# A change to a kernel

A Trainium2 kernel in raw Bass. Each change is traced through the code before it is run; then its result is given, and at the end why.

## The inputs

The reference program's inputs, by name, type and shape:

~~~text
x: float32 [4, 512, 128]
ctx_1024: float32 [4, 32, 128]
mask_BxS2_bk0: bool [4, 32]
mask_BxSxS2_if1: int32 [4, 512, 32]
g_xattn: float32 [4]
g_ffn: float32 [4]
L0_xattn_Wq: float32 [128, 128]
L0_xattn_bq: float32 [128]
L0_xattn_Wk: float32 [128, 128]
L0_xattn_bk: float32 [128]
L0_xattn_Wv: float32 [128, 128]
L0_xattn_bv: float32 [128]
L0_xattn_Wo: float32 [128, 128]
L0_xattn_bo: float32 [128]
L0_ffn_weight: float32 [128, 128]
L0_ffn_bias: float32 [128]
L0_ffn_delta_w: float32 [128, 4]
L0_ffn_delta_act: float32 [1]
L1_xattn_Wq: float32 [128, 128]
L1_xattn_bq: float32 [128]
L1_xattn_Wk: float32 [128, 128]
L1_xattn_bk: float32 [128]
L1_xattn_Wv: float32 [128, 128]
L1_xattn_bv: float32 [128]
L1_xattn_Wo: float32 [128, 128]
L1_xattn_bo: float32 [128]
L1_ffn_Wr: float32 [128, 8]
L1_ffn_br: float32 [8]
L1_ffn_W1: float32 [8, 128, 512]
L1_ffn_b1: float32 [8, 512]
L1_ffn_g1: float32 [8, 512]
L1_ffn_be1: float32 [8, 512]
L1_ffn_W2: float32 [8, 512, 128]
L1_ffn_b2: float32 [8, 128]
L1_ffn_g2: float32 [8, 128]
L1_ffn_be2: float32 [8, 128]
L2_xattn_ln1_g: float32 [128]
L2_xattn_ln1_b: float32 [128]
L2_xattn_ln2_g: float32 [128]
L2_xattn_ln2_b: float32 [128]
L2_xattn_Wq: float32 [128, 1024]
L2_xattn_Wkv: float32 [128, 2048]
L2_xattn_Wo: float32 [1024, 128]
L2_ffn_w_ln1: float32 [128]
L2_ffn_Wq: float32 [128, 1024]
L2_ffn_Wkva: float32 [128, 48]
L2_ffn_Wkvb: float32 [16, 512]
L2_ffn_Wo: float32 [1024, 128]
L2_ffn_w_ln2: float32 [128]
L2_ffn_Wgate: float32 [128, 8]
L2_ffn_expert_bias: float32 [8]
L2_ffn_Wg: float32 [8, 128, 64]
L2_ffn_Wu: float32 [8, 128, 64]
L2_ffn_Wd: float32 [8, 64, 128]
L2_ffn_sWg: float32 [1, 128, 64]
L2_ffn_sWu: float32 [1, 128, 64]
L2_ffn_sWd: float32 [1, 64, 128]
L3_xattn_rms_scale: float32 [128]
L3_xattn_q_w: float32 [4, 128, 32]
L3_xattn_kv_w: float32 [2, 1, 128, 32]
L3_xattn_out_w: float32 [4, 32, 128]
L3_ffn_gate_w: float32 [64, 128]
L3_ffn_gate_bias: float32 [64]
L3_ffn_eg_w: float32 [64, 64, 128]
L3_ffn_eu_w: float32 [64, 64, 128]
L3_ffn_ed_w: float32 [64, 128, 64]
L3_ffn_sg_w: float32 [128, 128]
L3_ffn_su_w: float32 [128, 128]
L3_ffn_sd_w: float32 [128, 128]
~~~

## The kernel

This version passes the check below. Parts that the changes do not touch are left out, as marked.

~~~python
import concourse.bass as bass
from concourse import mybir
from collections import namedtuple
from contextlib import ExitStack
from itertools import chain
import numpy as np
FP32 = mybir.dt.float32
BF16 = mybir.dt.bfloat16
I32 = mybir.dt.int32
ALU = mybir.AluOpType
ACT = mybir.ActivationFunctionType
AX = mybir.AxisListType
P = 128
B, S, D = 4, 512, 128
T = S // P
K = 32
NK2 = S + K
# ... lines 18 to 21 left out
H2, HD2 = 16, 64
PAIRS = H2 * HD2 // P
LAT, ROPE, NOPE = 16, 32, 32
# ... lines 25 to 38 left out
def flamingo_kernel(nc, a, at, early_at, out):
    with ExitStack() as ctx:
        sem_sets = ([], [])
        def sems(parity, names, behind=None):
            first = behind.end if behind else 0
# ... lines 44 to 50 left out
        def sb(name, shape, dt=FP32):
            return ctx.enter_context(nc.sbuf_tensor(name, shape, dt))
        psum = ctx.enter_context(nc.psum_tensor("psum", [P, 8 * 512], FP32))
        def bank(i, n=1):
            return psum[:, 512 * i:512 * (i + n)]
        def chained(eng, sem, start=0):
            count = [start]
            def link(instruction):
                count[0] += 1
                instruction.then_inc(sem, 1)
                eng.wait_ge(sem, count[0])
            return link
# ... lines 63 to 72 left out
        def resident(name, *shape):
            offset, rows = at[name]
# ... lines 75 to 78 left out
        def early(name, *shape):
            offset, rows = early_at[name]
            return part(region_b, offset, [rows, *shape])
        ident, causal, fold32 = resident("ident", P), resident("causal", P), resident("fold32", 32)
# ... lines 83 to 96 left out
        wq2, wkv2, wo2 = resident("wq2", H2 * HD2), resident("wkv2", 2 * H2 * HD2), resident("wo2", PAIRS, D)
# ... lines 98 to 161 left out
        xn = sb("xn", [P, T, D])
        xnt = sb("xnt", [P, S])
        big = part(region_c, 0, [P, T, 512])
        pt = sb("pt", [P, 2, 512])
        red = sb("red", [P, T * H1])
        red2 = sb("red2", [P, T * H1])
        qtt = part(region_b, 0, [P, PAIRS, S])
        turned_f = part(region_a, 0, [P, 4, T, S])
        krot = part(region_a, 4 * T * S, [P, S])
        ktt = part(region_a, 5 * H2 * HD2, [P, PAIRS, NK2])
        kvt = sb("kvt", [P, NK2 + K])
        vtok = part(region_a, 0, [P, 5, H2 * HD2])
        aot = part(region_c, 0, [P, PAIRS, S])
        rows2 = sb("rows2", [P, 3 * 2 * NK2])
        prob2 = part(rows2, 0, [P, 3, 2 * NK2])
        turned = sb("turned", [P, 2 * 2 * T * 256])
        turned2 = part(turned, 0, [P, 4, T, 256])
# ... lines 179 to 196 left out
        ctx2 = pt
        kctx = sb("kctx", [P, 2 * PAIRS, K])
        nmax = sb("nmax", [P, T * H2])
        psum_of = sb("psum_of", [P, T * H2])
        rinv = sb("rinv", [P, T * H2])
# ... lines 202 to 209 left out
        gsum = sb("gsum", [P, T])
# ... lines 211 to 226 left out
        set_m = record(stats=stats, mv=mv, rstd=rstd, rtmp=rtmp, rstd2=rstd2, xn=xn, xnt=xnt, m8=m8, lg=lg, lge=lge, comb=comb,
                       gsum=gsum)
        set_f = record(stats=sb("stats_f", [P, T, 6]), mv=sb("mv_f", [P, T, 2]), rstd=sb("rstd_f", [P, T]),
                       rtmp=sb("rtmp_f", [P, T]), rstd2=sb("rstd2_f", [P, T]), xn=xn_f, xnt=xnt_f, m8=sb("m8_f", [P, T, 8]),
                       lg=sb("lg_f", [P, T, 8]), lge=sb("lge_f", [P, T, 8]), comb=sb("comb_f", [P, T, 8]),
                       gsum=sb("gsum_f", [P, T]))
# ... lines 233 to 235 left out
        def over(ap, axis, shape):
            return ap.unsqueeze(axis).broadcast_to(shape)
# ... lines 238 to 273 left out
        def load_weights(sp, names, sem):
            lo, hi = at[names[0]][0], at[names[1]][0]
# ... lines 276 to 440 left out
        NORM = ("stat", "mv", "rstd", "xn", "xt", "xnt")
        LOADS = ("load0", "load1", "load2", "load3")
        def norm_stats(dve, s, src, w, n=0):
# ... lines 444 to 519 left out
        def front(s, b, bk):
# ... lines 521 to 672 left out
            def vector(dve):
# ... lines 674 to 699 left out
                mx, rs = red[:, 0:T], red2[:, 0:T]
# ... lines 701 to 740 left out
                nc.vector.tensor_tensor(acc_f, bk.rearrange("p (t d) -> p t d", t=T),
                                        over(fb0[:, :], 1, [P, T, D]), ALU.add).then_inc(s.taken, 1)
# ... lines 743 to 750 left out
                for n in range(T + 2):
                    if n < T:
                        yield 23 + n
                        dve.wait_ge(s.made, made[f"sc1_{n}"])
                        nc.vector.tensor_tensor(heads(n), bk.rearrange("p (g k) -> p g k", k=K),
                                                over(cap1[:, n, :], 1, [P, H1, K]), ALU.min).then_inc(s.taken, 1)
                        dve.wait_ge(s.taken, made[f"sc1_{n}"])
                        nc.vector.tensor_reduce(red[:, H1 * n:H1 * (n + 1)], heads(n), AX.X, ALU.max).then_inc(s.maxed, 1)
                    if n >= 2:
# ... lines 760 to 763 left out
                        nc.vector.reciprocal(red2[:, H1 * t:H1 * (t + 1)], red[:, H1 * t:H1 * (t + 1)]).then_inc(s.rsum, 1)
                for half in range(2):
                    yield 29 + 3 * half
                    rows = slice(2 * half, 2 * half + 2)
                    dve.wait_ge(s.made, made[f"v1_{half}"])
                    nc.vector.tensor_tensor(acc_f[:, rows, :], bk[:, 0:2 * D].rearrange("p (t d) -> p t d", t=2),
                                            over(bo1[:, :], 1, [P, 2, D]), ALU.add).then_inc(s.taken, 1)
# ... lines 771 to 773 left out
            def gpsimd(pool):
# ... lines 775 to 785 left out
                for dst, src in ((kblk1, kt1), (vblk1, vt1)):
                    nc.gpsimd.tensor_tensor(dst[:, :, :], over(src[:, :], 1, [P, H1, K]),
                                            over(hmask1[:, :], 2, [P, H1, K]), ALU.mult).then_inc(s.blk, 1)
                yield 7
                pool.wait_ge(s.kvx, 1)
                for dst, src in ((kblk3, kt3[:, 0, :]), (vblk3, vt3[:, :])):
                    nc.gpsimd.tensor_tensor(dst[:, :, :], over(src, 1, [P, H3, K]),
                                            over(hmask3[:, :], 2, [P, H3, K]), ALU.mult).then_inc(s.blk, 1)
# ... lines 794 to 799 left out
                for n in range(T + 2):
                    yield 23 + n
                    if n < T:
                        pool.wait_ge(s.maxed, n + 1)
                        nc.gpsimd.tensor_tensor(heads(n), heads(n), over(red[:, H1 * n:H1 * (n + 1)], 2, [P, H1, K]),
                                                ALU.subtract).then_inc(s.shifted, 1)
# ... lines 806 to 820 left out
        def moe_1(s, b, w):
# ... lines 822 to 827 left out
            def y_rows(e, t):
                lo = (D + 1) * (t % 2)
                return y_bank(e, t // 2)[:, lo:lo + D + 1]
            def sums(e):
                rows = psum[:, 512 * (3 + 2 * (e % 2)):512 * (5 + 2 * (e % 2))].rearrange("p (h c) -> p h c", h=2)
                return (rows[:, :, 0:2 * (D + 1)].rearrange("p h (t c) -> p h t c", c=D + 1)[:, :, :, D],
                        rows[:, :, 2 * (D + 1):2 * (D + 1) + 2])
            def four(ap):
# ... lines 836 to 873 left out
            def scalar(act):
                act.wait_ge(s.xt, 1)
                nc.scalar.activation(w.xnt[:, :], bank(1), ACT.Copy).then_inc(s.xnt, 1)
                act.wait_ge(s.gshift, 1)
                nc.scalar.activation(w.lge[:, :, 0:8], w.lge[:, :, 0:8], ACT.Exp).then_inc(s.gexp, 1)
                def relu_hidden(e, f):
# ... lines 880 to 882 left out
                    nc.scalar.activation(chunk(hid, e, f), up_bank(FC * e + f), ACT.Relu,
                                         bias=b1_t[:, f, e:e + 1]).then_inc(s.relu, 1)
# ... lines 885 to 890 left out
                for i in range(E8 + 2):
# ... lines 892 to 898 left out
                    if i == 0:
                        act.wait_ge(s.gt, 1)
                        nc.scalar.activation(gate_t, bank(6)[0:E8, :], ACT.Copy).then_inc(s.gts, 1)
# ... lines 902 to 988 left out
            def tensor(pe):
                transpose_tokens(pe, s, w.xn, bank(1))
                pe.wait_ge(s.xnt, 1)
                for t in range(T):
                    mm = nc.tensor.matmul(bank(5)[:, 8 * t:8 * t + 8], w.xnt[:, P * t:P * (t + 1)], wr1[:, :],
                                          start=True, stop=True)
                mm.then_inc(s.logits, 1)
                def gate_rows():
                    pe.wait_ge(s.comb, 1)
                    for t in range(T):
                        mm = nc.tensor.transpose(bank(6)[0:E8, P * t:P * (t + 1)], w.comb[:, t, 0:8], ident[:, :])
# ... lines 1000 to 1005 left out
                def up(e, f):
# ... lines 1007 to 1011 left out
                    nc.tensor.matmul(up_bank(k), w1[:, e, P * f:P * (f + 1)], w.xnt[:, :],
                                     start=True, stop=True).then_inc(s.h, 1)
                def down(e, half):
# ... lines 1015 to 1017 left out
                    if half == 0 and e == 1:
                        pe.wait_ge(s.be, 2)
                    for t in (2 * half, 2 * half + 1):
                        for f in range(FC):
                            nc.tensor.matmul(y_rows(e, t), hid[:, e % 2, S * f + P * t:S * f + P * (t + 1)],
                                             w2[:, FC * e + f, :], start=(f == 0), stop=(f == FC - 1))
                def squares(e):
                    pe.wait_ge(s.total, e + 1)
                    for t in range(T):
                        at_col = 2 * (D + 1) + t % 2
                        mm = nc.tensor.matmul(y_bank(e, t // 2)[:, at_col:at_col + 1],
                                              hsq[:, e % 2, P * t:P * (t + 1)], ones_col, start=True, stop=True)
                    mm.then_inc(s.y, 1)
                for i in range(E8 + 1):
                    if i < E8:
                        up(i, 0)
                        up(i, 1)
                    yield 4 * i
                    if i >= 1:
                        down(i - 1, 0)
                    if i == 0:
                        gate_rows()
                    yield 4 * i + 1
                    if i < E8:
                        up(i, 2)
                        up(i, 3)
                    yield 4 * i + 2
                    if i >= 1:
                        down(i - 1, 1)
# ... lines 1047 to 1079 stand in the diff
                def _(sp):
                    clear_set(sp, 1 - k % 2)
                @block.gpsimd
# ... lines 1083 to 1097 stand in the diff
                    pe.wait_ge(s.xnt, 1)
                    for n, (kind, c) in enumerate(jobs):
                        w = wq2 if kind == "q" else wkv2
                        if n >= 4:
                            pe.wait_ge(s.ev_act if kind == "q" else s.ev_dve, n // 2 - 1)
                        nc.tensor.matmul(bank(n % 4), w[:, P * c:P * (c + 1)], kvt[:, 0:S], start=True,
                                         stop=True).then_inc(s.pq, 1)
                    for c in range(PAIRS):
# ... lines 1106 to 1123 stand in the diff
                            pe.wait_ge(s.ex, 2 * (u - 1))
# ... lines 1125 to 1183 stand in the diff
                            mm = nc.tensor.matmul(bank(0)[:, P * t:P * (t + 1)], aot[:, g, P * t:P * (t + 1)],
                                                  wo2[:, g, :], start=(g == 0), stop=(g == PAIRS - 1))
                    mm.then_inc(s.y, 1)
                @block.scalar
                def _(act):
                    for lo in (S, NK2):
                        nc.scalar.activation(kvt[:, lo:lo + K], kvcs[:, b % 2, :], ACT.Copy)
                    act.wait_ge(s.xt, 1)
                    nc.scalar.activation(kvt[:, 0:S], bank(7), ACT.Identity, bias=lb2[:, 0:1],
                                         scale=lg2[:, 0:1]).then_inc(s.xnt, 1)
                    for c in range(PAIRS):
# ... lines 1195 to 1238 stand in the diff
                    norm_apply(dve, s, 2, w, w.rstd2, w.xn, s.xn, x)
                    for c in range(PAIRS):
                        dve.wait_ge(s.pq, 2 * c + 2)
                        nc.vector.tensor_copy(ktt[:, c, 0:S], bank((2 * c + 1) % 4)).then_inc(s.ev_dve, 1)
                    dve.wait_ge(s.pq, 2 * PAIRS + 1)
                    for j in range(2):
                        lo = 64 * j
# ... lines 1246 to 1279 stand in the diff
        ATTENTION_2F = (*NORM, "pq", "cosm", "sinm", "rot", "lat", "latv", "s", "mx", "ex", "ri", "pn", "ta", "tb", "ca", "cb",
                        "o", "on", "y", "y1")
        def attention_2f(k, b):
            s = sems(k % 2, ATTENTION_2F)
            x, w = xs[b % 3], set_m
            units = PAIRS * T
            LAG = 3
            groups = PAIRS // 2
            def keys(u):
                return P * (u % T + 1)
            def s_bank(u, j):
                return bank(2 * (u % 2) + j)
            def both_scores(u):
                return bank(2 * (u % 2), 2).rearrange("p (j k) -> p j k", j=2)[:, :, 0:keys(u)]
            def rows_of(u):
                return part(rows2, 2 * S * (u % 4), [P, 2, S]) if u % 4 < 3 else part(turned, 0, [P, 2, S])
            def turned_to(u, j):
                p, t = u // T, u % T
                return turned_f[:, 2 * (p % 2) + j, 0:t + 1, P * t:P * (t + 1)]
            def o_bank(p):
                return bank(6 + p // 2 % 2)
            with nc.Block() as block:
                @block.sync
                def _(sp):
                    clear_set(sp, 1 - k % 2)
                @block.gpsimd
                def _(pool):
                    norm_rstd(pool, s, w, LN_EPS)
# ... lines 1308 to 1311 left out
                    for n in range(PAIRS + 1):
                        pool.wait_ge(s.sinm, n + 1)
                        pool.wait_ge(s.cosm, n + 1)
                        dst = krot[:, :] if n == 0 else qtt[:, n - 1, :]
                        nc.gpsimd.tensor_tensor(dst, dst, pt[:, n % 2, :], ALU.add).then_inc(s.rot, 1)
                    for u in range(units):
                        pool.wait_ge(s.ri, u + 1)
                        rows = rows_of(u)[:, :, 0:keys(u)]
                        nc.gpsimd.tensor_tensor(rows, rows, over(rinv[:, 2 * u:2 * u + 2], 2, [P, 2, keys(u)]),
                                                ALU.mult).then_inc(s.pn, 1)
                @block.tensor
                def _(pe):
                    transpose_tokens(pe, s, xn, bank(7))
                    pe.wait_ge(s.xnt, 1)
                    for n in range(PAIRS + 1):
# ... lines 1327 to 1331 left out
                        for j, w in enumerate((wa, wb)):
                            mm = nc.tensor.matmul(bank(2 * (n % 2) + j), w[:, 2 * c:2 * c + 2, :].rearrange("p h k -> p (h k)"),
                                                  xnt[:, :], start=True, stop=True)
                        mm.then_inc(s.pq, 1)
                    for t in range(T):
                        mm = nc.tensor.matmul(bank(6)[:, LAT * t:LAT * (t + 1)], xnt[:, P * t:P * (t + 1)],
                                              mka[:, 0, 32:48], start=True, stop=True)
                    mm.then_inc(s.lat, 1)
                    pe.wait_ge(s.cosm, PAIRS + 1)
                    pe.wait_ge(s.sinm, PAIRS + 1)
                    pe.wait_ge(s.latv, 1)
                    def scores(u):
                        p, t, n = u // T, u % T, keys(u)
                        if u >= 2:
                            pe.wait_ge(s.ex, 2 * (u - 1))
                        if t == 0:
                            pe.wait_ge(s.rot, p + 2)
                        pieces = 1 if t == 0 else 2
                        for h in range(pieces):
                            cols = slice(n // pieces * h, n // pieces * (h + 1))
                            for j in range(2):
                                lo = 64 * j
                                nc.tensor.matmul(s_bank(u, j)[:, cols], qtt[lo:lo + 64, p, P * t:P * (t + 1)],
                                                 krot[lo:lo + 64, cols], start=(h == 0), stop=True, skip_group_check=True)
                        for j in range(2):
                            mm = nc.tensor.matmul(s_bank(u, j)[:, n - P:n], ident_h[:, :], causal_h[:, :],
                                                  start=False, stop=True, skip_group_check=True)
                        mm.then_inc(s.s, 1)
                    def turn(u, j):
                        pe.wait_ge(s.pn, u + 1)
                        if u >= 1:
                            pe.wait_ge(s.ca if j == 0 else s.cb, u)
                        for k in range(u % T + 1):
                            mm = nc.tensor.transpose(bank(4 + j)[:, P * k:P * (k + 1)], rows_of(u)[:, j, P * k:P * (k + 1)],
                                                     ident[:, :])
                        mm.then_inc(s.ta if j == 0 else s.tb, 1)
                    def values(p):
                        pe.wait_ge(s.ca, T * (p + 1))
                        pe.wait_ge(s.cb, T * (p + 1))
                        if p >= 4 and p % 2 == 0:
                            pe.wait_ge(s.on, p // 2 - 1)
                        for k in range(T):
                            for j in range(2):
                                lo = 2 * LAT * (2 * (p % 2) + j)
                                mm = nc.tensor.matmul(o_bank(p)[lo:lo + 2 * LAT, P * k:S], latv[:, k, :],
                                                      turned_f[:, 2 * (p % 2) + j, k, P * k:S],
                                                      start=(k == 0), stop=(k == T - 1), skip_group_check=True)
                        mm.then_inc(s.o, 1)
# ... lines 1380 to 1387 left out
                    pe.wait_ge(s.on, groups)
# ... lines 1389 to 1394 left out
                def _(act):
                    act.wait_ge(s.xt, 1)
                    nc.scalar.activation(xnt[:, :], bank(7), ACT.Copy).then_inc(s.xnt, 1)
                    act.wait_ge(s.lat, 1)
                    nc.scalar.activation(latv[:, :, 0:LAT], bank(6)[:, 0:LAT * T].rearrange("p (t l) -> p t l", l=LAT),
                                         ACT.Copy).then_inc(s.latv, 1)
                    def exps(u):
                        act.wait_ge(s.mx, u + 1)
                        if u >= 4:
                            act.wait_ge(s.ta, u - 3)
                            act.wait_ge(s.tb, u - 3)
                        for j in range(2):
                            nc.scalar.activation(rows_of(u)[:, j, 0:keys(u)], s_bank(u, j)[:, 0:keys(u)], ACT.Exp,
                                                 bias=nmax[:, 2 * u + j:2 * u + j + 1],
                                                 accum_out=psum_of[:, 2 * u + j:2 * u + j + 1]).then_inc(s.ex, 1)
                    def copy_first(u):
                        act.wait_ge(s.ta, u + 1)
                        if u >= 2 * T:
                            act.wait_ge(s.o, u // T - 1)
                        nc.scalar.activation(turned_to(u, 0), bank(4)[:, 0:keys(u)].rearrange("p (k q) -> p k q", q=P),
                                             ACT.Copy).then_inc(s.ca, 1)
                    def copy_heads(g):
                        act.wait_ge(s.o, 2 * (g + 1))
                        nc.scalar.activation(aot[:, g, :], bank(6 + g % 2), ACT.Copy).then_inc(s.on, 1)
# ... lines 1419 to 1426 left out
                def _(dve):
                    norm_stats(dve, s, x, w)
                    norm_apply(dve, s, 2, w, w.rstd2, w.xn, s.xn, x)
                    for n in range(PAIRS + 1):
                        dve.wait_ge(s.pq, n + 1)
                        dst = krot[:, :] if n == 0 else qtt[:, n - 1, :]
                        if n >= 2:
                            dve.wait_ge(s.rot, n - 1)
                        nc.vector.tensor_tensor(dst, bank(2 * (n % 2)), cos2[:, :], ALU.mult).then_inc(s.cosm, 1)
                        nc.vector.tensor_tensor(pt[:, n % 2, :], bank(2 * (n % 2) + 1), sin2[:, :], ALU.mult).then_inc(s.sinm, 1)
                    def row_max(u):
                        dve.wait_ge(s.s, u + 1)
                        nc.vector.tensor_reduce(nmax[:, 2 * u:2 * u + 2], both_scores(u), AX.X, ALU.max,
                                                negate=True).then_inc(s.mx, 1)
                    def reciprocals(u):
                        dve.wait_ge(s.ex, 2 * (u + 1))
                        nc.vector.reciprocal(rinv[:, 2 * u:2 * u + 2], psum_of[:, 2 * u:2 * u + 2]).then_inc(s.ri, 1)
                    def copy_second(u):
                        dve.wait_ge(s.tb, u + 1)
                        if u >= 2 * T:
                            dve.wait_ge(s.o, u // T - 1)
                        nc.vector.tensor_copy(turned_to(u, 1), bank(5)[:, 0:keys(u)].rearrange("p (k q) -> p k q", q=P)).then_inc(s.cb, 1)
# ... lines 1449 to 1470 left out
        def back(s, b, bk, bk_sum, w):
# ... lines 1472 to 1478 left out
            def rows(c):
# ... lines 1480 to 1483 left out
            def tensor(pe):
                def up(name, weights_of, c):
                    free_for(pe, name)
                    nc.tensor.matmul(bk[0:rows(c), :], weights_of, w.xnt[:, :], start=True, stop=True).then_inc(s.made, 1)
# ... lines 1488 to 1499 left out
                pe.wait_ge(s.xn, T)
# ... lines 1501 to 1540 left out
                pe.wait_ge(s.xn, 2 * T)
# ... lines 1542 to 1567 left out
            def scalar(act):
                def silu(c):
                    act.wait_ge(s.made, made[f"g{c}"])
                    nc.scalar.activation(hsb_m[0:rows(c), :], bk[0:rows(c), :], ACT.Silu).then_inc(s.taken, 1)
                yield 3
                act.wait_ge(s.made, made["xt2"])
                nc.scalar.activation(w.xnt[:, :], bk, ACT.Copy).then_inc(s.taken, 1)
                yield 5
                act.wait_ge(s.gshift, 1)
                nc.scalar.activation(w.lge[:, :, 0:8], w.lge[:, :, 0:8], ACT.Exp).then_inc(s.gexp, 1)
# ... lines 1578 to 1582 left out
                nc.scalar.activation(gate3t_m[:, 0, :], bk[0:96, :], ACT.Copy).then_inc(s.taken, 1)
# ... lines 1584 to 1595 left out
            def vector(dve):
# ... lines 1597 to 1655 left out
                mx, rs = red[:, 0:g], red2[:, 0:g]
# ... lines 1657 to 1687 left out
        def load_experts_3(sp, s):
            loads = (s.load0, s.load1, s.load2, s.load3)
            for c in range(CH3):
                if c >= 4:
                    sp.wait_ge(loads[c % 4], 48 * (c // 4))
                lo = ed3_lo + 4 * D * c
# ... lines 1694 to 1897 left out
def kernel(**inputs):
# ... lines 1899 to 1910 left out
    rows = np.arange(P)
    def wide(m):
        return np.asarray(m).reshape(m.shape[0], -1)
    def row(v):
        return np.broadcast_to(v.reshape(1, -1), (P, v.size))
# ... lines 1916 to 1990 left out
~~~

## The check

Each version is built for the chip and then run in the instruction-level simulator with its race detector on. The run must end, and the outputs must be finite and agree with the reference within bounds. A version can fail by a data race, a semaphore race, a deadlock, NaN or inf, wrong values, a read of memory that it has not written, or a refusal by the build. The simulator fills memory that was never written with NaN and refuses most reads of bytes that still belong to an earlier tile.

## Change 1, to the kernel above

~~~diff
--- before.py
+++ after.py
@@ -1047,33 +1047,50 @@
                         squares(i - 1)
                     yield 4 * i + 3
             return record(tensor=tensor, vector=vector, scalar=scalar, gpsimd=gpsimd)
-        ATTENTION_2 = (*NORM, "pq", "ev_act", "ev_dve", "vq", "s", "mx", "ex", "ri", "pna", "pnb", "pnc", "ta", "tb", "tc", "ca",
-                       "cb", "cc", "o", "oc", "on", "zero", "y")
+        ATTENTION_2 = (*NORM, "pq", "ev_act", "ev_dve", "cx", "cx_copied", "cx_max", "v", "v_act", "v_dve", "s", "mx", "dve", "shifted",
+                       "cx_exp", "ex", "ri", "pn", "pc", "t", "ca", "cb", "cc", "o", "oc", "on", "zero", "y")
         def attention_2(k, b):
             s = sems(k % 2, ATTENTION_2)
             x, w = xs[b % 3], set_m
             units = PAIRS * T
-            LAG = 2
-            def main_bank(u, j):
-                return 3 * (u % 2) + 2 * j
-            def ctx_bank(u):
-                return 3 * (u % 2) + 1
-            def scores_of(u, j):
-                lo = 1536 * (u % 2) + (NK2 + 448) * j
-                return psum[:, lo:lo + NK2]
+            steps = units // 2
+            last_rows = (xn[:, :, :].rearrange("p t d -> p (t d)"), xnt[:, :])
+            def s_bank(u, j):
+                return bank(2 * (u % 2) + j)
             def both_scores(u):
-                lo = 1536 * (u % 2)
-                return bass.AP(psum, lo, [[8 * 512, P], [NK2 + 448, 2], [1, NK2]])
-            def heads_of(u, j):
-                return prob2[:, u % 3, NK2 * j:NK2 * (j + 1)]
-            def keys_of(u, j):
-                lo = (NK2 + K) * j
-                return prob2[:, u % 3, lo:lo + S]
-            def ctx_of(u):
-                return prob2[:, u % 3, S:S + 2 * K]
-            def turned_to(u, j):
-                p, t = u // T, u % T
-                return turned2[:, 2 * (t // 2) + j, :, P * (t % 2):P * (t % 2) + P]
+                return bank(2 * (u % 2), 2).rearrange("p (j k) -> p j k", j=2)
+            def row(u, j):
+                return rows2[:, 1024 * (u % 4) + 512 * j:1024 * (u % 4) + 512 * (j + 1)] if u % 4 < 3 else last_rows[j]
+            def ctx_rows(n):
+                return aot[:, n // 2, 4 * K * (n % 2):4 * K * (n % 2 + 1)]
+            def turned_to(n, i):
+                return turned2[:, 2 * (n % 2) + i % 2, :, P * (i // 2):P * (i // 2 + 1)]
+            def place(n, i):
+                return 4 * n + i + n // 2
+            def ctx_place(p):
+                return 9 * p + 8
+            def turn_bank(at_place):
+                return bank(4 + at_place % 3)
+            def wait_copied(pe, at_place):
+                p, r = at_place // 9, at_place % 9
+                done = 2 * (2 * p + r // 4) + r % 4 // 2 + 1
+                if r == 8:
+                    pe.wait_ge(s.cc, p + 1)
+                elif r % 2 == 0:
+                    pe.wait_ge(s.ca, done)
+                else:
+                    pe.wait_ge(s.cb, done)
+            def v_bank(n):
+                return bank(4 + n % 4)
+            def v_evict(copy, n):
+                k, half = n // 2, n % 2
+                if n < 8:
+                    return copy(vtok[:, k, 512 * half:512 * (half + 1)], v_bank(n))
+                for j in range(2):
+                    lo = K * j
+                    mm = copy(vtok[lo:lo + K, 4, 512 * half:512 * (half + 1)].rearrange("k (c j d) -> k c j d", j=2, d=HD2)[:, :, j, :],
+                              v_bank(n)[lo:lo + K, :].rearrange("k (c j d) -> k c j d", j=2, d=HD2)[:, :, j, :])
+                return mm
             jobs = [(kind, c) for c in range(PAIRS) for kind in ("q", "k")]
             with nc.Block() as block:
                 @block.sync
@@ -1083,15 +1100,21 @@
                 def _(pool):
                     nc.gpsimd.memset(vtok[0:2 * K, 4, :], 0.0).then_inc(s.zero, 1)
                     norm_rstd(pool, s, w, LN_EPS)
-                    for u in range(units):
+                    pool.wait_ge(s.cx_copied, T)
+                    def normalise(u):
                         pool.wait_ge(s.ri, u + 1)
-                        for j, done in ((0, s.pna), (1, s.pnb)):
-                            row = keys_of(u, j)
-                            nc.gpsimd.tensor_tensor(row, row, rinv[:, 2 * u + j:2 * u + j + 1].broadcast_to([P, S]),
-                                                    ALU.mult).then_inc(done, 1)
-                        row = ctx_of(u).rearrange("p (j k) -> p j k", j=2)
-                        nc.gpsimd.tensor_tensor(row, row, over(rinv[:, 2 * u:2 * u + 2], 2, [P, 2, K]),
-                                                ALU.mult).then_inc(s.pnc, 1)
+                        for j in range(2):
+                            nc.gpsimd.tensor_tensor(row(u, j), row(u, j), rinv[:, 2 * u + j:2 * u + j + 1].broadcast_to([P, S]),
+                                                    ALU.mult).then_inc(s.pn, 1)
+                    for n in range(steps):
+                        four = ctx_rows(n).rearrange("p (h k) -> p h k", k=K)
+                        pool.wait_ge(s.mx, 2 * n + 2)
+                        nc.gpsimd.tensor_tensor(four, four, over(nmax[:, 4 * n:4 * n + 4], 2, [P, 4, K]),
+                                                ALU.add).then_inc(s.shifted, 1)
+                        normalise(2 * n)
+                        normalise(2 * n + 1)
+                        nc.gpsimd.tensor_tensor(four, four, over(rinv[:, 4 * n:4 * n + 4], 2, [P, 4, K]),
+                                                ALU.mult).then_inc(s.pc, 1)
                 @block.tensor
                 def _(pe):
                     transpose_tokens(pe, s, xn, bank(7))
@@ -1106,18 +1129,13 @@
                         mm = nc.tensor.matmul(bank(6)[:, K * c:K * (c + 1)], wkv2[:, P * c:P * (c + 1)], kvt[:, S:NK2],
                                               start=True, stop=True)
                     mm.then_inc(s.pq, 1)
-                    for n in range(10):
-                        k, half = n // 2, n % 2
-                        rows = P if k < 4 else 2 * K
-                        tokens = kvt[:, P * k:P * k + rows]
-                        if n >= 2:
-                            pe.wait_ge(s.vq, n - 1)
-                        nc.tensor.matmul(bank(4 + n % 2)[0:rows, :], tokens,
-                                         wkv2[:, H2 * HD2 + 512 * half:H2 * HD2 + 512 * (half + 1)],
-                                         start=True, stop=True).then_inc(s.pq, 1)
                     pe.wait_ge(s.ev_act, PAIRS)
                     pe.wait_ge(s.ev_dve, PAIRS + 1)
-                    pe.wait_ge(s.vq, 10)
+                    for t in range(T):
+                        for p in range(PAIRS):
+                            mm = nc.tensor.matmul(bank(4 + t)[:, 2 * K * p:2 * K * (p + 1)], qtt[:, p, P * t:P * (t + 1)],
+                                                  kctx[:, 2 * p:2 * p + 2, :], start=True, stop=True)
+                        mm.then_inc(s.cx, 1)
                     def scores(u):
                         p, t = u // T, u % T
                         if u >= 2:
@@ -1125,59 +1143,70 @@
                         for half in range(2):
                             for j in range(2):
                                 lo = 64 * j
-                                nc.tensor.matmul(bank(main_bank(u, j))[:, 256 * half:256 * (half + 1)],
-                                                 qtt[lo:lo + 64, p, P * t:P * (t + 1)],
-                                                 ktt[lo:lo + 64, p, 256 * half:256 * (half + 1)], start=True, stop=True)
-                        if u >= 3:
-                            pe.wait_ge(s.cc, u - 2)
-                        both = bank(ctx_bank(u)).rearrange("p (a k) -> p a k", k=K)[:, 0:16:15, :]
-                        nc.tensor.matmul(both, qtt[:, p, P * t:P * (t + 1)], kctx[:, 2 * p:2 * p + 2, :],
-                                         start=True, stop=True).then_inc(s.s, 1)
-                    def turn(u, j):
-                        pe.wait_ge(s.pna if j == 0 else s.pnb, u + 1)
-                        if j == 1:
-                            pe.wait_ge(s.ca, u + 1)
-                        elif u >= 1:
-                            pe.wait_ge(s.cb, u)
+                                mm = nc.tensor.matmul(s_bank(u, j)[:, 256 * half:256 * (half + 1)],
+                                                      qtt[lo:lo + 64, p, P * t:P * (t + 1)],
+                                                      ktt[lo:lo + 64, p, 256 * half:256 * (half + 1)], start=True, stop=True)
+                        mm.then_inc(s.s, 1)
+                    def turn(n):
+                        for i in range(4):
+                            u, j = 2 * n + i // 2, i % 2
+                            pe.wait_ge(s.pn, 2 * u + j + 1)
+                            if place(n, i) >= 3:
+                                wait_copied(pe, place(n, i) - 3)
+                            for k in range(T):
+                                mm = nc.tensor.transpose(turn_bank(place(n, i))[:, P * k:P * (k + 1)],
+                                                         row(u, j)[:, P * k:P * (k + 1)], ident[:, :])
+                            mm.then_inc(s.t, 1)
+                    def turn_ctx(p):
+                        pe.wait_ge(s.pc, 2 * (p + 1))
+                        wait_copied(pe, ctx_place(p) - 3)
+                        for t in range(T):
+                            mm = nc.tensor.transpose(turn_bank(ctx_place(p))[0:2 * K, P * t:P * (t + 1)],
+                                                     aot[:, p, 2 * K * t:2 * K * (t + 1)], ident[:, :])
+                        mm.then_inc(s.t, 1)
+                    def values(n):
+                        p, half = n // 2, n % 2
+                        pe.wait_ge(s.ca, 2 * (n + 1))
+                        pe.wait_ge(s.cb, 2 * (n + 1))
+                        if p >= 1 and half == 0:
+                            pe.wait_ge(s.on, p)
                         for k in range(T):
-                            mm = nc.tensor.transpose(bank(6)[:, P * k:P * (k + 1)], keys_of(u, j)[:, P * k:P * (k + 1)],
-                                                     ident[:, :])
-                        mm.then_inc(s.ta if j == 0 else s.tb, 1)
-                    def turn_ctx(u):
-                        pe.wait_ge(s.pnc, u + 1)
-                        pe.wait_ge(s.ex, 2 * min(u + 2, units))
-                        nc.tensor.transpose(bank(ctx_bank(u + 1))[0:2 * K, P:2 * P], ctx_of(u), ident[:, :]).then_inc(s.tc, 1)
-                    def values(p, half, first):
-                        if first:
-                            pe.wait_ge(s.ca, T * p + 2 * half + 2)
-                            pe.wait_ge(s.cb, T * p + 2 * half + 2)
-                            if p >= 1 and half == 0:
-                                pe.wait_ge(s.on, p)
-                        for k in ((0, 1) if first else (2, 3)):
                             for j in range(2):
                                 lo = HD2 * j
-                                mm = nc.tensor.matmul(bank(7)[lo:lo + HD2, 256 * half:256 * (half + 1)],
-                                                      vtok[:, k, P * p + lo:P * p + lo + HD2], turned2[:, 2 * half + j, k, :],
-                                                      start=(half == 0 and k == 0), stop=(k == 3), skip_group_check=True)
-                        if not first:
-                            mm.then_inc(s.o, 1)
+                                nc.tensor.matmul(bank(7)[lo:lo + HD2, 256 * half:256 * (half + 1)],
+                                                 vtok[:, k, P * p + lo:P * p + lo + HD2], turned2[:, 2 * half + j, k, :],
+                                                 start=(half == 0 and k == 0), stop=(k == T - 1), skip_group_check=True)
                     def context(p):
-                        pe.wait_ge(s.cc, T * (p + 1))
+                        pe.wait_ge(s.cc, p + 1)
                         nc.tensor.matmul(bank(7), vtok[0:2 * K, 4, P * p:P * (p + 1)], ctx2[0:2 * K, p % 2, :],
                                          start=False, stop=True, skip_group_check=True).then_inc(s.oc, 1)
-                    for step in range(units + 5):
-                        v = step - 4
-                        if step >= 8 and step % 4 == 0:
-                            context(step // T - 2)
-                        if step < units:
-                            scores(step)
-                        if LAG <= step < units + LAG:
-                            turn(step - LAG, 0)
-                            turn_ctx(step - LAG)
-                        if 0 <= v < units:
-                            values(v // T, v % T // 2, v % 2 == 0)
-                        if LAG <= step < units + LAG:
-                            turn(step - LAG, 1)
+                    scores(0)
+                    scores(1)
+                    for n in range(10):
+                        k, half = n // 2, n % 2
+                        rows = P if k < 4 else 2 * K
+                        if n < 4:
+                            pe.wait_ge(s.cx_copied, n + 1)
+                        else:
+                            pe.wait_ge(s.v_act if n % 2 == 0 else s.v_dve, n // 2 - 1)
+                        nc.tensor.matmul(v_bank(n)[0:rows, :], kvt[:, P * k:P * k + rows],
+                                         wkv2[:, H2 * HD2 + 512 * half:H2 * HD2 + 512 * (half + 1)],
+                                         start=True, stop=True).then_inc(s.v, 1)
+                    for n in range(1, steps + 2):
+                        if n < steps:
+                            scores(2 * n)
+                            scores(2 * n + 1)
+                        if n == 1:
+                            pe.wait_ge(s.v_act, 5)
+                            pe.wait_ge(s.v_dve, 5)
+                        if n >= 2:
+                            values(n - 2)
+                            if n % 2 == 1:
+                                context(n // 2 - 1)
+                        if n <= steps:
+                            turn(n - 1)
+                            if n % 2 == 0:
+                                turn_ctx(n // 2 - 1)
                     pe.wait_ge(s.on, PAIRS)
                     for t in range(T):
                         for g in range(PAIRS):
@@ -1195,44 +1224,49 @@
                         act.wait_ge(s.pq, 2 * c + 1)
                         nc.scalar.activation(qtt[:, c, :], bank((2 * c) % 4), ACT.Copy,
                                              scale=float(HD2) ** -0.5).then_inc(s.ev_act, 1)
-                    for n in range(8):
-                        k, half = n // 2, n % 2
-                        act.wait_ge(s.pq, 2 + 2 * PAIRS + n)
-                        nc.scalar.activation(vtok[:, k, 512 * half:512 * (half + 1)], bank(4 + n % 2),
-                                             ACT.Copy).then_inc(s.vq, 1)
-                    act.wait_ge(s.zero, 1)
-                    for half in range(2):
-                        act.wait_ge(s.pq, 10 + 2 * PAIRS + half)
+                    for t in range(T):
+                        act.wait_ge(s.cx, t + 1)
+                        nc.scalar.activation(aot[:, :, 2 * K * t:2 * K * (t + 1)], bank(4 + t).rearrange("p (a k) -> p a k", k=2 * K),
+                                             ACT.Copy).then_inc(s.cx_copied, 1)
+                    def exps(u):
+                        act.wait_ge(s.mx, u + 1)
+                        if u >= 4:
+                            act.wait_ge(s.t, place((u - 4) // 2, 2 * (u % 2) + 1) + 1)
                         for j in range(2):
-                            lo = K * j
-                            mm = nc.scalar.activation(
-                                vtok[lo:lo + K, 4, 512 * half:512 * (half + 1)].rearrange("k (c j d) -> k c j d", j=2, d=HD2)[:, :, j, :],
-                                bank(4 + half)[lo:lo + K, :].rearrange("k (c j d) -> k c j d", j=2, d=HD2)[:, :, j, :], ACT.Copy)
-                        mm.then_inc(s.vq, 1)
-                    def exps(u, j):
-                        act.wait_ge(s.mx, u + 1)
-                        if j == 0 and u >= 3:
-                            act.wait_ge(s.tb, u - 2)
-                            act.wait_ge(s.tc, u - 2)
-                        nc.scalar.activation(heads_of(u, j), scores_of(u, j), ACT.Exp, bias=nmax[:, 2 * u + j:2 * u + j + 1],
-                                             accum_out=psum_of[:, 2 * u + j:2 * u + j + 1]).then_inc(s.ex, 1)
-                    def copy_first(u):
-                        act.wait_ge(s.ta, u + 1)
-                        if u >= T:
-                            act.wait_ge(s.o, u // 2 - 1)
-                        nc.scalar.activation(turned_to(u, 0), bank(6).rearrange("p (k q) -> p k q", q=P),
+                            nc.scalar.activation(row(u, j), s_bank(u, j), ACT.Exp, bias=nmax[:, 2 * u + j:2 * u + j + 1],
+                                                 accum_out=psum_of[:, 2 * u + j:2 * u + j + 1]).then_inc(s.ex, 1)
+                    def ctx_exps(n):
+                        act.wait_ge(s.shifted, n + 1)
+                        nc.scalar.activation(ctx_rows(n), ctx_rows(n), ACT.Exp).then_inc(s.cx_exp, 1)
+                    def copy_turned(n, i):
+                        act.wait_ge(s.t, place(n, i) + 1)
+                        nc.scalar.activation(turned_to(n, i), turn_bank(place(n, i)).rearrange("p (k q) -> p k q", q=P),
                                              ACT.Copy).then_inc(s.ca, 1)
                     def copy_heads(p):
                         act.wait_ge(s.oc, p + 1)
                         nc.scalar.activation(aot[:, p, :], bank(7), ACT.Copy).then_inc(s.on, 1)
-                    for step in range(units + 5):
-                        if step >= 8 and step % 4 == 0:
-                            copy_heads(step // T - 2)
-                        if LAG <= step < units + LAG:
-                            copy_first(step - LAG)
-                        if step < units:
-                            exps(step, 0)
-                            exps(step, 1)
+                    def evict(dst, src):
+                        return nc.scalar.activation(dst, src, ACT.Copy)
+                    exps(0)
+                    for n in range(0, 10, 2):
+                        act.wait_ge(s.v, n + 1)
+                        if n == 8:
+                            act.wait_ge(s.zero, 1)
+                        v_evict(evict, n).then_inc(s.v_act, 1)
+                    ctx_exps(0)
+                    exps(1)
+                    for n in range(1, steps + 3):
+                        if n >= 4 and n % 2 == 0:
+                            copy_heads(n // 2 - 2)
+                        if n < steps:
+                            exps(2 * n)
+                            ctx_exps(n)
+                        if n <= steps:
+                            copy_turned(n - 1, 0)
+                        if n < steps:
+                            exps(2 * n + 1)
+                        if n <= steps:
+                            copy_turned(n - 1, 2)
                 @block.vector
                 def _(dve):
                     norm_stats(dve, s, x, w)
@@ -1246,34 +1280,57 @@
                         mm = nc.vector.tensor_copy(kctx[lo:lo + 64, j:2 * PAIRS:2, :],
                                                    bank(6)[lo:lo + 64, 0:K * PAIRS].rearrange("p (c k) -> p c k", k=K))
                     mm.then_inc(s.ev_dve, 1)
+                    for t in range(T):
+                        dve.wait_ge(s.cx_copied, t + 1)
+                        nc.vector.tensor_reduce(red[:, H2 * t:H2 * (t + 1)].rearrange("p (a j) -> p a j", j=2),
+                                                aot[:, :, 2 * K * t:2 * K * (t + 1)].rearrange("p a (j k) -> p a j k", k=K),
+                                                AX.X, ALU.max, negate=True).then_inc(s.cx_max, 1)
+                    dve.wait_ge(s.cx_max, T)
+                    link = chained(dve, s.dve)
                     def row_max(u):
+                        p, t = u // T, u % T
+                        of_main = gsum[:, 2 * (u % 2):2 * (u % 2) + 2]
                         dve.wait_ge(s.s, u + 1)
-                        nc.vector.tensor_reduce(nmax[:, 2 * u:2 * u + 2], both_scores(u), AX.X, ALU.max,
-                                                negate=True).then_inc(s.mx, 1)
+                        link(nc.vector.tensor_reduce(of_main, both_scores(u), AX.X, ALU.max, negate=True))
+                        nc.vector.tensor_tensor(nmax[:, 2 * u:2 * u + 2], of_main, red[:, H2 * t + 2 * p:H2 * t + 2 * p + 2],
+                                                ALU.min).then_inc(s.mx, 1)
+                    def ctx_sums(n):
+                        dve.wait_ge(s.cx_exp, n + 1)
+                        link(nc.vector.tensor_reduce(red2[:, 4 * n:4 * n + 4], ctx_rows(n).rearrange("p (h k) -> p h k", k=K),
+                                                     AX.X, ALU.add))
                     def reciprocals(u):
+                        both = slice(2 * u, 2 * u + 2)
                         dve.wait_ge(s.ex, 2 * (u + 1))
-                        nc.vector.reciprocal(rinv[:, 2 * u:2 * u + 2], psum_of[:, 2 * u:2 * u + 2]).then_inc(s.ri, 1)
-                    def copy_second(u):
-                        dve.wait_ge(s.tb, u + 1)
-                        if u >= T:
-                            dve.wait_ge(s.o, u // 2 - 1)
-                        nc.vector.tensor_copy(turned_to(u, 1), bank(6).rearrange("p (k q) -> p k q", q=P)).then_inc(s.cb, 1)
-                    def copy_context(u):
-                        p, t = u // T, u % T
-                        dve.wait_ge(s.tc, u + 1)
+                        link(nc.vector.tensor_tensor(psum_of[:, both], psum_of[:, both], red2[:, both], ALU.add))
+                        nc.vector.reciprocal(rinv[:, both], psum_of[:, both]).then_inc(s.ri, 1)
+                    def copy_turned(n, i):
+                        dve.wait_ge(s.t, place(n, i) + 1)
+                        nc.vector.tensor_copy(turned_to(n, i), turn_bank(place(n, i)).rearrange("p (k q) -> p k q", q=P)).then_inc(s.cb, 1)
+                    def copy_ctx(p):
+                        dve.wait_ge(s.t, ctx_place(p) + 1)
                         if p >= 2:
                             dve.wait_ge(s.oc, p - 1)
-                        nc.vector.tensor_copy(ctx2[0:2 * K, p % 2, P * t:P * (t + 1)],
-                                              bank(ctx_bank(u + 1))[0:2 * K, P:2 * P]).then_inc(s.cc, 1)
-                    for step in range(units + 4):
-                        if LAG + 1 <= step < units + LAG + 1:
-                            copy_second(step - LAG - 1)
-                        if 1 <= step <= units:
-                            reciprocals(step - 1)
-                        if step < units:
-                            row_max(step)
-                        if LAG <= step < units + LAG:
-                            copy_context(step - LAG)
+                        nc.vector.tensor_copy(ctx2[0:2 * K, p % 2, :], turn_bank(ctx_place(p))[0:2 * K, :]).then_inc(s.cc, 1)
+                    for n in range(steps + 1):
+                        if n < steps:
+                            row_max(2 * n)
+                            row_max(2 * n + 1)
+                        if n == 0:
+                            for v in range(1, 10, 2):
+                                dve.wait_ge(s.v, v + 1)
+                                if v == 9:
+                                    dve.wait_ge(s.zero, 1)
+                                v_evict(nc.vector.tensor_copy, v).then_inc(s.v_dve, 1)
+                        if n < steps:
+                            ctx_sums(n)
+                            reciprocals(2 * n)
+                        if n >= 1:
+                            copy_turned(n - 1, 1)
+                            copy_turned(n - 1, 3)
+                        if n < steps:
+                            reciprocals(2 * n + 1)
+                        if n >= 1 and n % 2 == 0:
+                            copy_ctx(n // 2 - 1)
                     dve.wait_ge(s.y, 1)
                     nc.vector.scalar_tensor_tensor(out=x[:, :, :], in0=bank(0).rearrange("p (t d) -> p t d", t=T),
                                                    scalar=gate[:, 0, 2:3], in1=x[:, :, :], op0=ALU.mult, op1=ALU.add)
~~~

### Trace

1. Hunks in order.
 - Names: `pna/pnb/pnc/ta/tb/tc/vq` go; `cx, cx_copied, cx_max, v, v_act, v_dve, dve, shifted, cx_exp, pn, pc, t` come.
 - Helpers: scores in banks 0-3, rows in `rows2` plus `xn`/`xnt`, context rows in `aot`, turns in banks 4-6 by `place`, V in banks 4-7.
 - Pool: shift, two normalises and a context multiply per step.
 - PE: up-front context scores (banks 4-7), V after `scores(0)`, `scores(1)`, new turn, values and context order.
 - Act: context copies, half the V evictions, `exps`, `ctx_exps`, `copy_turned`, `copy_heads`.
 - DVE: context maxima in `red`, chained `row_max`, sums in `red2`, odd V evictions, `copy_ctx`.

2. Sizes. PAIRS = 8, units = 32, steps = 16, NK2 = 544. `rows2` has 3264 columns; the last row ends at 1024*2+1024 = 3072. `xn` and `xnt` give 512 each. `red` and `red2` are T*H1. `over(cap1[:, n, :], 1, [P, H1, K])` is matched with a 512-column bank split by K = 32, so H1 = 16 and both hold 64 columns, as `H2 * t` and `4 * n` need. `gsum` has 4 columns, used as 2*(u%2)..+2. No allocation is added. The set has 33 names against 28 before; the body of `sems` is left out.

3. Context scores. PE waits `ev_act` 8 and `ev_dve` 9, so `qtt` and `kctx` are complete and bank 6 has been read. Bank 7's reader preceded `s.xnt`. For each t, eight matmuls fill bank 4+t in 64-column pieces, each with start=True and nothing accumulating, so clearing the bits does no harm. The output slice is [P, 64] while the moving operand `kctx[:, 2 * p:2 * p + 2, :]` is [P, 2, 32]. The counts agree at 64. Does the builder demand equal ranks? The old output was [P, 2, K], so no printed passing line settles it; the Trainium skill does not say. This stays a residual risk.

4. Act copies bank 4+t to `aot[:, :, 64t:64t+64]`. `ctx_rows(n)` takes pair n//2 and columns 128*(n%2)..+128, which are units 2n and 2n+1 with two heads each: the order of `nmax[:, 4n:4n+4]`. For n = 5: pair 2, t = 2 and 3, units 10 and 11. This agrees.

5. Context data chain for step n. DVE reads maxima under `cx_copied`, then waits `cx_max` T. `row_max` takes the min of two negated maxima, which is the negated joint maximum. Pool waits `mx` 2n+2 and adds; act waits `shifted` n+1 and exponentiates in place; DVE waits `cx_exp` n+1 and sums. `reciprocals` adds `red2` to `psum_of` and inverts. Pool's last multiply follows `ri` 2n+2, which follows the DVE sum. PE's `turn_ctx(p)` waits `pc` 2(p+1). Could `copy_heads(p)` overwrite `aot[:, p, :]` too soon? It waits `oc` p+1, behind `cc` p+1, behind `turn_ctx(p)`. Closed.

6. DVE same-engine hazards. The Trainium skill's Vector page warns that a read after write on one engine needs a semaphore. `link` waits after the main maximum, the context sum and the added denominator. The reuse of a `gsum` pair two units later waits `s` u+3, behind `ex` 2(u+1), behind `mx` u+1 of the reader. Ordered.

7. V. n = 0..3 waits `cx_copied` n+1 for exactly bank 4+n. n = 4 waits `v_act` 1 (n = 0 evicted), n = 5 `v_dve` 1, n = 8 `v_act` 3 (n = 4), n = 9 `v_dve` 3 (n = 5). The last piece reads `kvt` columns 512..575 of 576. Both evictors of `vtok[.., 4, ..]` wait `zero` before writing over the memset. PE waits both counts at 5 before `turn(0)` and the first values.

8. Turn places. n = 0 gives 0..3, n = 1 gives 4..7, context 8, n = 2 gives 9..12, so `s.t` rises exactly as place+1. Place 3 waits place 0: `ca` 1. Place 8 waits place 5: p = 0, r = 5, `cb` 3, the copy of (1,1). Place 11 waits place 8: `cc` 1. The final context place 71 waits 68, r = 5 of p = 7: done = 2*(14+1)+0+1 = 31, the copy (15,1). All match the copy order, act on even i and DVE on odd i.

9. `turned2` reuse: the old `s.o` waits are gone. `copy_turned(n, i)` overwrites data that `values(n-2)` reads. That values call is in PE trip n; `turn(n)` is in trip n+1. The TensorE page has matmuls starting and completing in program order, so `s.t` for turn n certifies that the earlier reads are done. For n = 2: `values(0)` is in trip 2, `turn(2)` in trip 3.

10. Row reuse: `exps(u)` for u >= 4 waits place((u-4)//2, 2*(u%2)+1)+1. u = 4 waits place(0,1)+1 = 2, both heads of unit 0. u = 7 waits place(1,3)+1 = 8, both heads of unit 3. First use of `xn` and `xnt` is `exps(3)`; the opening transposes ended before act passed `xt`. `ctx2` slot reuse waits `oc` p-1, the context of p-2.

11. Deadlock at the start: PE issues scores 0 and 1 before V; DVE takes both maxima, then evicts odd V; act does `exps(0)`, even V, then `ctx_exps(0)`, whose shift needs only `mx` 2. A middle trip n: PE scores need trip n-1 exponentials; act `exps(2n)` needs `row_max(2n)` and turn n-2; `ctx_exps(n)` needs pool step n, whose predecessor needs `reciprocals(2n-1)` from DVE trip n-1. That sits behind copies of turn n-2, issued in PE trip n-1. In `turn(n-1)`, i = 3 waits act's copy of i = 0, which act issues after `ctx_exps(n)` without needing i = 3. DVE's copies (n-1,1) and (n-1,3) precede `reciprocals(2n-1)`, and the latter depends only on act's continuing. No cycle.

12. Tail: PE trip 16 does `values(14)`, `turn(15)`, `turn_ctx(7)`; trip 17 does `values(15)`, `context(7)`. Act trip 18 does `copy_heads(7)`. DVE trip 16 does `copy_ctx(7)`. PE's `on` 8 is met.

13. Bank 7: `values(2p)` waits `on` p; start=True on half 0, k = 0 clears the bank's bits in each quadrant; half 1 then overwrites where bits are clear, and context accumulates. Banks 0-3 are reused under `ex` 2(u-1), which follows `mx`. No two engines share a bank unordered.

14. Every buffer and count closes. The riskiest access is the unguarded overwrite of `turned2`, closed by `act.wait_ge(s.t, place(n, i) + 1)`, its DVE twin and PE order. The operand rank in step 3 is the remaining doubt. The forecast is a pass.

Verdict before the run: it passes the check (chance of passing: 86 in 100).

### Result

The version passed the check. It also gave the right result on a Trainium2 chip.

## Why change 1 passed

A near version failed with a data race:

~~~text
PsumBankConflict: PSUM bank conflict (core 0): Activation READ(psum) and the earlier DVE READ(psum) both use PSUM bank 4, partitions 0-31, and nothing orders them: the earlier instruction is DVE instruction #491 and engine Activation is only synchronized with DVE instructions through #490.
Prior Instruction I-3577 : DVE TensorReduce wait:S[odd_9]>=1 out=[dt.float32@red_set:[[64, 128], [1, 16]]] in=[dt.float32@psum_set+2048:[[4096, 128], [32, 16], [1, 32]]] op=AluOpType.max axis=AxisListType.X negate=True  update:S[odd_11]++1
[cut]
~~~

From that version to this one:

~~~diff
--- before.py
+++ after.py
@@ -1188,5 +1188,4 @@
                         if n < 4:
                             pe.wait_ge(s.cx_copied, n + 1)
-                            pe.wait_ge(s.cx_max, n + 1)
                         else:
                             pe.wait_ge(s.v_act if n % 2 == 0 else s.v_dve, n // 2 - 1)
@@ -1283,6 +1282,7 @@
                     mm.then_inc(s.ev_dve, 1)
                     for t in range(T):
-                        dve.wait_ge(s.cx, t + 1)
-                        nc.vector.tensor_reduce(red[:, H2 * t:H2 * (t + 1)], bank(4 + t).rearrange("p (h k) -> p h k", k=K),
+                        dve.wait_ge(s.cx_copied, t + 1)
+                        nc.vector.tensor_reduce(red[:, H2 * t:H2 * (t + 1)].rearrange("p (a j) -> p a j", j=2),
+                                                aot[:, :, 2 * K * t:2 * K * (t + 1)].rearrange("p a (j k) -> p a j k", k=K),
                                                 AX.X, ALU.max, negate=True).then_inc(s.cx_max, 1)
                     dve.wait_ge(s.cx_max, T)
~~~

The easiest place to break is PSUM banks 4 to 7 just after the context scores, where the scalar engine copies each bank out and the vector engine takes maxima of the same scores. The line that keeps it right is `dve.wait_ge(s.cx_copied, t + 1)` together with the source `aot[:, :, 2 * K * t:2 * K * (t + 1)]`: the maxima are read from SBUF after the copy. Only the scalar engine reads the bank, and PE refills it behind `pe.wait_ge(s.cx_copied, n + 1)`.

The near version had `dve.wait_ge(s.cx, t + 1)` and reduced `bank(4 + t)` directly, so both readers were released by the same PE increment. Its message names a DVE TensorReduce from `psum_set+2048`, bank 4's first column, against an Activation read with nothing between them. The Activation instruction is cut off; it is likely the context copy for t = 0.

The rule is in the message and in the Trainium skill's PSUM page: two engines on one bank and quadrant at once collide, two reads included. The near version's `pe.wait_ge(s.cx_max, n + 1)` ordered PE behind the reduction but not the two readers. It could go once the reduction left the bank. `aot` stays safe: Pool's shift waits `mx`, which follows `dve.wait_ge(s.cx_max, T)`.

The trace in hindsight. The forecast was right. Steps 5 and 7 hold the deciding waits, but step 5 says only "DVE reads maxima under `cx_copied`" and never sets the reduction's source, `aot`, against the scalar copy of the same bank. Step 13's "No two engines share a bank unordered" is true but was asserted for banks 4 to 7 rather than shown.

Step 11 is false in "DVE's copies (n-1,1) and (n-1,3) precede `reciprocals(2n-1)`". In trip n they precede `reciprocals(2n+1)`; `reciprocals(2n-1)` stands in trip n-1, behind the copies (n-2,1) and (n-2,3). Its conclusion of no cycle survives, since turn n-1 needs only `ri` up to 2n.

The pass settles step 3's doubt about the operand ranks [P, 64] and [P, 2, 32].

To carry over. When a change makes two engines consume one PSUM result, check whether both read the same bank behind the same producer semaphore: two reads collide too, so order one behind the other or let the second read the first's SBUF copy.
